# A change to a kernel

A Trainium2 kernel in raw Bass. Each change is traced through the code before it is run; then its result is given, and at the end why.

## The inputs

From the reference program:

~~~python
kernel_name = 'mk_macaron_d1_jaxref_r8_b28879'
_drawn_inputs = setup_inputs
def setup_inputs(seed: int=0):
    np.random.seed(seed)
    _w = jnp.asarray
    def _L0_attn_setup():
        import jax, jax.numpy as jnp
        import numpy as np
        D_MODEL = 256
        D_HEAD = 128
        N_HEADS = 16
        D_LATENT = 64
        B = 2
        S = 256
        key = jax.random.key(seed)
        ks = jax.random.split(key, 6)
        sc = 0.02
        return {'x': jax.random.normal(ks[0], (B, S, D_MODEL), jnp.float32), 'W_down': jax.random.normal(ks[1], (D_LATENT, D_MODEL), jnp.float32) * sc, 'W_uk': jax.random.normal(ks[2], (N_HEADS * D_HEAD, D_LATENT), jnp.float32) * sc, 'W_uv': jax.random.normal(ks[3], (N_HEADS * D_HEAD, D_LATENT), jnp.float32) * sc, 'W_q': jax.random.normal(ks[4], (N_HEADS * D_HEAD, D_MODEL), jnp.float32) * sc, 'W_o': jax.random.normal(ks[5], (D_MODEL, N_HEADS * D_HEAD), jnp.float32) * sc}
    _L0_attn_in = _L0_attn_setup()
    def _L0_ffn_setup():
        import jax, jax.numpy as jnp
        import numpy as np
        import math
        NUM_EXPERTS = 12
        TOP_K = 2
        CAP_FACTOR = 1.25
        key = jax.random.key(seed)
        k0, k1, k2, k3, k4 = jax.random.split(key, 5)
        B, S, H, F = (4, 512, 256, 32)
        hidden_states = jax.random.normal(k0, (B, S, H), jnp.float32)
        gate_w = jax.random.normal(k1, (NUM_EXPERTS, H), jnp.float32) * 0.02
        w1 = jax.random.normal(k2, (NUM_EXPERTS, F, H), jnp.float32) * 0.02
        w2 = jax.random.normal(k3, (NUM_EXPERTS, H, F), jnp.float32) * 0.02
        w3 = jax.random.normal(k4, (NUM_EXPERTS, F, H), jnp.float32) * 0.02
        return dict(hidden_states=hidden_states, gate_w=gate_w, w1=w1, w2=w2, w3=w3)
    _L0_ffn_in = _L0_ffn_setup()
    _d = {'L0_attn_x': _L0_attn_in['x'], 'L0_attn_W_down': _L0_attn_in['W_down'], 'L0_attn_W_uk': _L0_attn_in['W_uk'], 'L0_attn_W_uv': _L0_attn_in['W_uv'], 'L0_attn_W_q': _L0_attn_in['W_q'], 'L0_attn_W_o': _L0_attn_in['W_o'], 'L0_ffn_gate_w': _L0_ffn_in['gate_w'], 'L0_ffn_w1': _L0_ffn_in['w1'], 'L0_ffn_w2': _L0_ffn_in['w2'], 'L0_ffn_w3': _L0_ffn_in['w3']}
    _x0 = _d['L0_attn_x']
    _d['L0_attn_x'] = jax.random.normal(jax.random.fold_in(jax.random.key(seed), 1), (2, 512, 256), dtype=_x0.dtype)
    del _x0
    return _d
def setup_inputs(seed=0):
    import zlib
    import numpy as np
    out = dict(_drawn_inputs(seed))
    spreads = {}
    factors = {'L0_attn_W_down': 7.206,
     'L0_attn_W_uk': 8.0,
     'L0_attn_W_uv': 6.324,
     'L0_attn_W_q': 8.0,
     'L0_attn_W_o': 6.436,
     'L0_ffn_gate_w': 8.0,
     'L0_ffn_w1': 8.0,
     'L0_ffn_w2': 8.0,
     'L0_ffn_w3': 8.0}
    for name, (base, spread) in spreads.items():
        noise = np.random.default_rng([zlib.crc32(name.encode()), seed]).standard_normal(out[name].shape)
        drawn = base * np.exp(spread * noise) if base else spread * noise
        out[name] = jnp.asarray(drawn.astype(out[name].dtype))
    for name, factor in factors.items():
        out[name] = (out[name] * factor).astype(out[name].dtype)
    return out
~~~

## The kernel

This version passes the check below. Parts that the changes do not touch are left out, as marked.

~~~python
import concourse.bass as bass
from concourse import mybir
from contextlib import ExitStack
def bass_macaron_moe_mla_moe(
    nc: bass.Bass,
    x_in: bass.AP,
    W_down: bass.AP,
    W_uk: bass.AP,
    W_uv: bass.AP,
    W_q: bass.AP,
    W_o: bass.AP,
    gate_w: bass.AP,
    w1: bass.AP,
    w2: bass.AP,
    w3: bass.AP,
    out: bass.AP,
):
    F32 = mybir.dt.float32
    BF16 = mybir.dt.bfloat16
    FP16 = mybir.dt.float16
    I32 = mybir.dt.int32
    ALU = mybir.AluOpType
    ACT = mybir.ActivationFunctionType
    AX = mybir.AxisListType
    P = 128
    B, SEQ, D = x_in.shape
    T = B * SEQ
    NB = T // P
    SB = SEQ // P
    DC = D // P
    HALF = T // 2
    HB = HALF // P
    E, F, _ = w1.shape
    EF = E * F
    FC = EF // P
    EPC = P // F
    CAP = -(-T * 5 // (E * 4))
    LAT = W_down.shape[0]
    H = W_uk.shape[0] // P
    NP = H // 2
    SCALE = 1.0 / float(P) ** 0.5
    EPS = 1e-5
    HUGE = 1.5e38
    HEAD_UNITS = [[(0, 2, 0), (0, 0, 3 * P)], [(0, 3, 0)], [(0, 1, 0), (1, 1, 2 * P)],
                  [(1, 2, 0), (1, 0, 3 * P)], [(1, 3, 0)]]
    HU = len(HEAD_UNITS)
    UNITS = 2 * HU
    LAST_UNIT = [2, 4]
    SCORE_BANK = [0, 1, 7, 2, 0, 1, 2, 0, 1, 7]
    HELD_BY = [-3, -2, -1, -4, 0, 1, 3, 4, 5, None]
    Y_BANK = [0, 1, 2, 3, 4, 6, 0, 1]
    OUT_BANK = [2, 0, 1, 7, 3, 2, 5, 4]
# ... lines 53 to 55 left out
    with ctx:
        def sb(name, shape, dt):
            return ctx.enter_context(nc.sbuf_tensor(name, shape, dt))
        def sem(name):
            return ctx.enter_context(nc.semaphore(name))
        ident = sb("ident", [P, P], F32)
        identb = sb("identb", [P, P], BF16)
        tri = sb("tri", [P, P], BF16)
# ... lines 64 to 66 left out
        rank = sb("rank", [P, NB, E], F32)
        sel = sb("sel", [P, FC, P], BF16)
        X = sb("X", [P, NB, D], F32)
        xn = sb("xn", [P, NB, D], F32)
# ... lines 71 to 78 left out
        ffn_buf = sb("ffn_buf", [P, 4, T], F32)
        g = ffn_buf[:, 0:FC, :]
        h1c = ffn_buf[:, FC, :].rearrange("p (b n) -> p b n", b=2)
        cT = sb("cT", [P, NP, 2, NB, P], BF16)
        cT_flat = cT[:, :, :, :, :].rearrange("p i a n t -> p (i a n t)")
        taken = [0]
        def within_cT(size, dt):
            at = taken[0]
            taken[0] += size * (2 if dt == F32 else 1)
            assert taken[0] <= NP * 2 * NB * P
            piece = cT_flat[:, at:taken[0]]
            return piece.bitcast(F32) if dt == F32 else piece
        hT_hi = within_cT(FC * T, BF16).rearrange("p (j t) -> p j t", j=FC)
        hT_lo = within_cT(FC * T, BF16).rearrange("p (j t) -> p j t", j=FC)
        lg = sb("lg", [P, NB, E], F32)
        eq = sb("eq", [P, NB, E], F32)
# ... lines 95 to 104 left out
        wgtT = sb("wgtT", [P, T], BF16)
        w1n = within_cT(FC * D, F32).rearrange("p (j d) -> p j d", j=FC)
        w3n = within_cT(FC * D, F32).rearrange("p (j d) -> p j d", j=FC)
        w2n = within_cT(DC * EF, F32).rearrange("p (c f) -> p c f", c=DC)
        gaten = sb("gaten", [E, D], F32)
        wdn = sb("wdn", [LAT, D], F32)
        gateT = sb("gateT", [P, DC, E], F32)
        gate_rest = sb("gate_rest", [P, DC, E], F32)
        gate_parts = sb("gate_parts", [P, DC, 3, E], BF16)
        w1T = [sb("w1T_hi", [P, DC, EF], BF16), sb("w1T_lo", [P, DC, EF], BF16)]
        w3T = [sb("w3T_hi", [P, DC, EF], BF16), sb("w3T_lo", [P, DC, EF], BF16)]
        w2T = [sb("w2T_hi", [P, FC, D], BF16), sb("w2T_lo", [P, FC, D], BF16)]
        wdT = [sb("wdT_hi", [P, DC, 2, LAT], BF16), sb("wdT_lo", [P, DC, 2, LAT], BF16)]
        wuk = within_cT(H * LAT, F32).rearrange("p (h l) -> p h l", h=H)
# ... lines 119 to 141 left out
        bank = [ctx.enter_context(nc.psum_tensor(f"bank{i}", [P, 512], F32)) for i in range(8)]
        ld = {n: sem(f"ld_{n}") for n in ("x0", "x1", "gate", "w1", "w3", "w2", "wd", "wq", "wuk", "wuv", "wo")}
        sel_rows = sem("sel_rows")
        ones_ready = sem("ones_ready")
# ... lines 146 to 172 left out
        x_added = [sem(f"x_added{i}") for i in range(3)]
        w_ps = sem("w_ps")
        w_hi = sem("w_hi")
        w_lo = sem("w_lo")
        gate_step = sem("gate_step")
        m_ps = sem("m_ps")
# ... lines 179 to 216 left out
        def weight_splits():
            for n, wT in enumerate((w1T, w3T)):
                for c in range(DC):
                    yield bank[2 * n + c][:, 0:EF], [t[:, c, :] for t in wT]
            yield bank[4][:, 0:2 * D], [t[:, 0:2, :].rearrange("p j d -> p (j d)") for t in w2T]
            yield bank[5][:, 0:D], [t[:, 2, :] for t in w2T]
            src = bank[5][:, D:D + DC * LAT].rearrange("p (c l) -> p c l", c=DC)
            yield src.unsqueeze(2).to_broadcast([P, DC, 2, LAT]), [t[:, :, :, :] for t in wdT]
        N_W = 2 * DC + 3
        GATE_AT = D + DC * LAT
        def tokens(t):
            return slice(t * HALF, (t + 1) * HALF)
        def blk(n):
            return slice(n * P, (n + 1) * P)
        def beyond(i, j):
            return isinstance(i, int) and i * UNITS + j >= NP * UNITS
        @block.sync
        def _(sp):
            sp.dma_start(X[:, 0:HB // 2, :], x_d[:, 0:HB // 2, :]).then_inc(ld["x0"], 16)
            sp.dma_start(w3n[:, :, :], w3.rearrange("e f d -> (e f) d").rearrange("(j p) d -> p j d", p=P)).then_inc(ld["w3"], 16)
            sp.dma_start(gaten[:, :], gate_w).then_inc(ld["gate"], 16)
            for c in range(DC):
                sp.dma_start(w2n[:, c, :].rearrange("p (e f) -> p e f", e=E),
                             w2[:, blk(c), :].rearrange("e p f -> p e f")).then_inc(ld["w2"], 16)
            sp.dma_start(wdn[:, :], W_down).then_inc(ld["wd"], 16)
            sp.dma_start(wq, W_q.rearrange("(h p) d -> p h d", p=P)).then_inc(ld["wq"], 16)
            sp.dma_start(wuk[:, :, :], W_uk.rearrange("(h p) l -> p h l", p=P)).then_inc(ld["wuk"], 16)
            sp.dma_start(wo, W_o.rearrange("(c p) n -> p c n", p=P)).then_inc(ld["wo"], 16)
            sp.dma_start(wuv[:, :, :], W_uv.rearrange("(h p) l -> p h l", p=P)).then_inc(ld["wuv"], 16)
            sp.wait_ge(woT_hi, 8)
            def transpose_context(i, first, until, done):
                for part, c in enumerate((c_hi, c_lo)):
                    sp.dma_start_transpose(cT[:, i, part, first:until, :],
                                           c[:, i, first:until, :].rearrange("p n c -> p (n c)")).then_inc(done, 16)
# ... lines 251 to 271 left out
        def _(pool):
            nc.gpsimd.memset(onesb[:, :], 1.0).then_inc(ones_ready, 1)
            nc.gpsimd.memset(ident[:, :], 0.0)
            nc.gpsimd.memset(tri[:, :], 1.0)
            nc.gpsimd.memset(maskneg[:, :], 0.0)
# ... lines 277 to 280 left out
            pool.wait_ge(const_step, 1)
            nc.gpsimd.affine_select(out=ident[:, :], in_=ident[:, :], compare_op=ALU.not_equal, fill=1.0,
                                    base=0, pattern=[[-1, P]], channel_multiplier=1)
            nc.gpsimd.affine_select(out=tri[:, :], in_=tri[:, :], compare_op=ALU.is_ge, fill=0.0,
# ... lines 285 to 288 left out
            nc.gpsimd.affine_select(out=sel[:, :, :], in_=sel[:, :, :], compare_op=ALU.not_equal, fill=1.0,
                                    base=0, pattern=[[EPC, FC], [1, EPC], [0, F]], channel_multiplier=-1).then_inc(const_step, 1)
            pool.wait_ge(const_step, 2)
            nc.gpsimd.tensor_copy(identb[:, :], ident[:, :])
            for row in range(1, 4):
                if row > 1:
                    pool.wait_ge(sel_rows, row - 1)
                nc.gpsimd.affine_select(out=sel[:, :, :], in_=sel[:, :, :], compare_op=ALU.not_equal, fill=1.0, base=row * E,
                                        pattern=[[EPC, FC], [1, EPC], [0, F]], channel_multiplier=-1).then_inc(sel_rows, 1)
            def ffn(L):
                for c in range(DC):
                    pool.wait_ge(xT_32[L], c + 1)
                    nc.gpsimd.tensor_tensor(xT_lo[:, c, tokens(0)], xT[:, c, :], xT_hi[:, c, tokens(0)],
                                            ALU.subtract).then_inc(xTlo_ready[2 * L], 1)
                if L == 0:
                    pool.wait_ge(w_lo, N_W + 1)
                    nc.gpsimd.tensor_copy(gate_parts[:, :, 0, :], gateT[:, :, :]).then_inc(gate_step, 1)
                    pool.wait_ge(gate_step, 1)
                    nc.gpsimd.tensor_tensor(gate_rest[:, :, :], gateT[:, :, :], gate_parts[:, :, 0, :], ALU.subtract).then_inc(gate_step, 1)
                    pool.wait_ge(gate_step, 2)
                    nc.gpsimd.tensor_copy(gate_parts[:, :, 1, :], gate_rest[:, :, :]).then_inc(gate_step, 1)
                    pool.wait_ge(gate_step, 3)
                    nc.gpsimd.tensor_tensor(gate_parts[:, :, 2, :], gate_rest[:, :, :], gate_parts[:, :, 1, :], ALU.subtract).then_inc(gate_step, 1)
                for s in (0, 1, 3):
                    t, j = divmod(s, FC)
                    pool.wait_ge(hThi_ready[L], s + 1)
                    nc.gpsimd.tensor_tensor(hT_lo[:, j, tokens(t)], g[:, j, tokens(t)], hT_hi[:, j, tokens(t)],
                                            ALU.subtract).then_inc(hTlo_pool[L], 1)
            ffn(0)
            pool.wait_ge(hTlo_dve[0], 3)
            pool.wait_ge(ld["wuv"], 16)
            nc.gpsimd.tensor_copy(wuv_hl[0][:, :, :], wuv[:, :, :]).then_inc(wuv_hi, 1)
            pool.wait_ge(wuv_hi, 1)
            nc.gpsimd.tensor_tensor(wuv_hl[1][:, :, :], wuv[:, :, :], wuv_hl[0][:, :, :], ALU.subtract).then_inc(wuv_lo, 1)
            pool.wait_ge(n_hi, 4)
            def divide_context(i, side):
                for b in range(B):
                    of_head = slice(LAT * side, LAT * (side + 1))
                    pool.wait_ge(rsum_ready, i * (2 * B) + (side * B + b + 1))
                    pool.wait_ge(ctx_free, i * (2 * B) + (side * B + B + b + 1))
                    nc.gpsimd.tensor_tensor(cst[:, b, :, :], craw[:, b, :, :],
                                            rsum[:, b, :].unsqueeze(2).to_broadcast([P, SB, LAT]), ALU.mult).then_inc(cst_ready, 1)
                    pool.wait_ge(cst_ready, i * (2 * B) + (side * B + b + 1))
                    hi, lo = (c[:, bass.ds(i, 1), SB * b:SB * (b + 1), of_head].rearrange("p i n l -> p (i n) l") for c in (c_hi, c_lo))
                    nc.gpsimd.tensor_copy(hi, cst[:, b, :, :]).then_inc(chi_ready, 1)
                    pool.wait_ge(chi_ready, i * (2 * B) + (side * B + b + 1))
                    nc.gpsimd.tensor_tensor(lo, cst[:, b, :, :], hi, ALU.subtract).then_inc(clo_ready, 1)
# ... lines 336 to 341 left out
        def _(act):
            act.dma_start(X[:, HB // 2:HB, :], x_d[:, HB // 2:HB, :]).then_inc(ld["x0"], 16)
            act.dma_start(w1n[:, :, :], w1.rearrange("e f d -> (e f) d").rearrange("(j p) d -> p j d", p=P)).then_inc(ld["w1"], 16)
            act.dma_start(X[:, HB:NB, :], x_d[:, HB:NB, :]).then_inc(ld["x1"], 16)
            def layernorm_std(i, t):
                act.wait_ge(var_ready[i], t + 1)
                half = slice(t * HB, (t + 1) * HB)
                nc.scalar.activation(std[:, half], ve[:, half], ACT.Sqrt).then_inc(std_ready[i], 1)
            def split_xT(L, t):
                for c in range(DC):
                    act.wait_ge(xT_ps[2 * L], DC * t + c + 1)
                    nc.scalar.copy(xT_hi[:, c, tokens(t)], bank[6 - 2 * t + c][:, :]).then_inc(xThi_ready[2 * L], 1)
                if t == 0:
                    for c in range(DC):
                        nc.scalar.copy(xT[:, c, :], bank[6 + c][:, :]).then_inc(xT_32[L], 1)
            def ffn(L):
                def copy_h1(s):
                    act.wait_ge(h_ps[L], s + 1)
                    if s >= 2:
                        act.wait_ge(z_ready[L], s - 1)
                    nc.scalar.copy(h1c[:, s % 2, :], bank[2 * (s % 2)][:, :]).then_inc(h1_ready[L], 1)
                def silu(s):
                    t, j = divmod(s, FC)
                    act.wait_ge(z_ready[L], s + 1)
                    nc.scalar.activation(g[:, j, tokens(t)], g[:, j, tokens(t)], ACT.Silu).then_inc(silu_ready[L], 1)
                def split_h(s):
                    t, j = divmod(s, FC)
                    act.wait_ge(hw_ready[L], s + 1)
                    nc.scalar.copy(hT_hi[:, j, tokens(t)], g[:, j, tokens(t)]).then_inc(hThi_ready[L], 1)
                copy_h1(0)
                split_xT(L, 1)
                copy_h1(1)
                silu(0)
                silu(1)
                act.wait_ge(dlt_ready[L], 1)
                nc.scalar.activation(share[:, 0, :], dlt[:, :], ACT.Tanh, scale=-0.5)
                nc.scalar.activation(share[:, 1, :], dlt[:, :], ACT.Tanh, scale=0.5).then_inc(share_ready[L], 1)
                copy_h1(2)
                copy_h1(3)
                silu(2)
                silu(3)
                split_h(0)
                split_h(1)
                copy_h1(4)
                silu(4)
                split_h(2)
                copy_h1(5)
                split_h(3)
                silu(5)
                for s in range(4, 2 * FC):
                    split_h(s)
            layernorm_std(0, 0)
            for k, (src, dst) in enumerate(weight_splits()):
                act.wait_ge(w_ps, N_W if k >= N_W - 2 else k + 1)
                nc.scalar.copy(dst[0], src).then_inc(w_hi, 1)
                if k == 2 * DC - 1:
                    split_xT(0, 0)
            layernorm_std(0, 1)
            ffn(0)
            layernorm_std(1, 0)
            for k in range(4):
                act.wait_ge(m_ps, k + 1)
                c, hg = divmod(k, 2)
                nc.scalar.activation(Mq[0][:, c, 8 * hg:8 * hg + 8, :].rearrange("p h l -> p (h l)"), bank[4 + k][:, :],
                                     ACT.Copy, scale=SCALE).then_inc(m_hi, 1)
                if k == 0:
                    layernorm_std(1, 1)
            for k in range(2 * DC):
                t, c = divmod(k, DC)
                act.wait_ge(xT_ps[1], k + 1)
                nc.scalar.copy(xT_hi[:, c, tokens(t)], bank[k][:, :]).then_inc(xThi_ready[1], 1)
            def split_woT(k):
                act.wait_ge(woT_ps, k + 1)
                nc.scalar.copy(woT[0][:, 2 * k:2 * k + 2, :].rearrange("p h d -> p (h d)"), bank[4 + k % 3][:, :]).then_inc(woT_hi, 1)
            def split_N(k):
                act.wait_ge(n_ps, k + 1)
                nc.scalar.copy(Nv[0][:, 2 * k:2 * k + 2, :].rearrange("p h d -> p (h d)"), bank[3 + k][:, :]).then_inc(n_hi, 1)
            def split_queries(i, t):
                if not isinstance(i, int):
                    act.wait_ge(u_moved[t], i * 64)
                act.wait_ge(u_ps, i * 2 + (t + 1))
                nc.scalar.copy(stage[:, 0, tokens(t)], bank[7][:, :]).then_inc(u_hi, 1)
            def exponent(i, j):
                u = j % UNITS
                act.wait_ge(max_ready, i * UNITS + (j + 1))
                for n, (b, q, at) in enumerate(HEAD_UNITS[u % HU]):
                    cols = slice(at, at + P * (q + 1))
                    last = nc.scalar.activation(prob[:, u % 2, cols], bank[SCORE_BANK[u]][:, cols], ACT.Exp,
                                                bias=nmax[:, u, n:n + 1])
                last.then_inc(prob_ready, 1)
            def split(i, j):
                act.wait_ge(pT_ps, i * UNITS + (j + 1))
                nc.scalar.copy(pT_hi[:, j % 2, :], bank[3 + j % 2][:, :]).then_inc(pThi_ready, 1)
            def attention_step(i, j, queries=True):
                if not beyond(i, j + 3):
                    exponent(i, j + 3)
                if queries and j in (1, 3):
                    split_queries(i + 1, j // 2)
                if not beyond(i, j + 2):
                    split(i, j + 2)
# ... lines 442 to 465 left out
            def split_last_context(b):
                act.wait_ge(ctx_free, (H - 1) * B + B + b + 1)
                nc.scalar.copy(c_hi[:, NP - 1, SB * b:SB * (b + 1), LAT:2 * LAT], cst[:, b, :, :]).then_inc(chi_last, 1)
            split_last_context(0)
            split_last_context(1)
            layernorm_std(2, 0)
            split_xT(1, 0)
            layernorm_std(2, 1)
            ffn(1)
        @block.vector
        def _(dve):
            steps = [0]
            def link(ins):
                steps[0] += 1
                ins.then_inc(dve_step, 1)
                dve.wait_ge(dve_step, steps[0])
            def variances(i, t):
                half = range(HB * t, HB * (t + 1))
                if i == 0:
                    dve.wait_ge(ld[f"x{t}"], 16 * (2 - t))
                for n in half:
                    nc.vector.bn_stats(st[:, n, :], X[:, n, :]).then_inc(st_ready, 1)
                aggregate(i, t)
            def statistics(k, n, waited):
                dve.wait_ge(x_added[k], waited)
                nc.vector.bn_stats(st[:, bass.ds(n, 1), :].rearrange("p a s -> p (a s)"),
                                   X[:, bass.ds(n, 1), :].rearrange("p a d -> p (a d)")).then_inc(st_ready, 1)
            def aggregate(i, t):
                half = range(HB * t, HB * (t + 1))
                dve.wait_ge(st_ready, NB * i + HB * (t + 1))
                for n in half:
                    last = nc.vector.bn_aggr(mv[:, n, :], st[:, n, :])
                link(last)
                nc.vector.tensor_scalar_add(ve[:, HB * t:HB * (t + 1)], mv[:, HB * t:HB * (t + 1), 1], EPS).then_inc(var_ready[i], 1)
            def normalise_tokens(i, t):
                dve.wait_ge(std_ready[i], t + 1)
                link(nc.vector.reciprocal(rstd[:, HB * t:HB * (t + 1)], std[:, HB * t:HB * (t + 1)]))
                for n in range(HB * t, HB * (t + 1)):
                    nc.vector.tensor_scalar(xn[:, n, :], X[:, n, :], mv[:, n, 0:1], rstd[:, n:n + 1],
                                            ALU.subtract, ALU.mult).then_inc(xn_ready[i], 1)
            def split_xT(L):
                for c in range(DC):
                    dve.wait_ge(xThi_ready[2 * L], DC + c + 1)
                    nc.vector.tensor_tensor(xT_lo[:, c, tokens(1)], bank[4 + c][:, :], xT_hi[:, c, tokens(1)],
                                            ALU.subtract).then_inc(xTlo_ready[2 * L], 1)
            def split_weights(ks):
                for k, (src, dst) in enumerate(weight_splits()):
                    if k in ks:
                        dve.wait_ge(w_hi, N_W if k >= N_W - 2 else k + 1)
                        nc.vector.tensor_tensor(dst[1], src, dst[0], ALU.subtract).then_inc(w_lo, 1)
            def over_experts(v):
                return v.unsqueeze(2).to_broadcast([P, NB, E])
            def choose(L, src, k):
                link(nc.vector.reduce_max(top[:, k, :], src, AX.X))
                link(nc.vector.tensor_tensor(eq[:, :, :], src, over_experts(top[:, k, :]), ALU.is_equal))
                link(nc.vector.tensor_tensor(tb[:, :, :], eq[:, :, :], rank[:, :, :], ALU.mult))
                link(nc.vector.reduce_max(tr[:, k, :], tb[:, :, :], AX.X))
                nc.vector.tensor_tensor(chosen[:, k, :, :], tb[:, :, :], over_experts(tr[:, k, :]),
                                        ALU.is_equal).then_inc(chosen_ready[L], 1)
                dve.wait_ge(chosen_ready[L], k + 1)
            def ffn(L):
                def product(s):
                    t, j = divmod(s, FC)
                    dve.wait_ge(h1_ready[L], s + 1)
                    nc.vector.tensor_tensor(g[:, j, tokens(t)], h1c[:, s % 2, :], bank[2 * (s % 2) + 1][:, :],
                                            ALU.mult).then_inc(z_ready[L], 1)
                def weigh(s):
                    t, j = divmod(s, FC)
                    dve.wait_ge(wexp_ps[L], s + 1)
                    dve.wait_ge(silu_ready[L], s + 1)
                    nc.vector.tensor_tensor(g[:, j, tokens(t)], g[:, j, tokens(t)], bank[5 + 2 * (s % 2)][:, :],
                                            ALU.mult).then_inc(hw_ready[L], 1)
                def split_h(s):
                    t, j = divmod(s, FC)
                    dve.wait_ge(hThi_ready[L], s + 1)
                    nc.vector.tensor_tensor(hT_lo[:, j, tokens(t)], g[:, j, tokens(t)], hT_hi[:, j, tokens(t)],
                                            ALU.subtract).then_inc(hTlo_dve[L], 1)
# ... lines 543 to 556 left out
                link(nc.vector.scalar_tensor_tensor(
                    out=kept[:, :, :, :].rearrange("p s n e -> p (s n e)"), in0=bank[5][:, 0:2 * NB * E],
                    scalar=float(CAP), in1=chosen[:, :, :, :].rearrange("p s n e -> p (s n e)"),
                    op0=ALU.is_le, op1=ALU.mult))
                link(nc.vector.tensor_tensor(kept[:, :, :, :].rearrange("p s n e -> p (s n) e"),
                                             kept[:, :, :, :].rearrange("p s n e -> p (s n) e"),
                                             rw[:, :, :].rearrange("p s n -> p (s n)").unsqueeze(2).to_broadcast([P, 2 * NB, E]),
                                             ALU.mult))
                hi, lo = (wgt_hl[:, :, part * 2 * E:(part + 1) * 2 * E].rearrange("p n (s e) -> p s n e", s=2) for part in range(2))
                link(nc.vector.tensor_copy(hi, kept[:, :, :, :]))
                nc.vector.tensor_tensor(lo, kept[:, :, :, :], hi, ALU.subtract).then_inc(wgt_ready[L], 1)
                product(2)
                dve.wait_ge(wgtT_ps[L], 1)
                nc.vector.tensor_copy(wgtT[:, :], bank[6][:, :].bitcast(BF16)).then_inc(wgtT_ready[L], 1)
                product(3)
                weigh(0)
                weigh(1)
                product(4)
                weigh(2)
                weigh(3)
                split_h(2)
                product(5)
                weigh(4)
                weigh(5)
                split_h(4)
                split_h(5)
                for n in range(NB):
                    dve.wait_ge(y_ps[L], n + 1)
                    nc.vector.tensor_tensor(X[:, n, :], X[:, n, :], bank[Y_BANK[n]][:, 0:D], ALU.add).then_inc(x_added[2 * L], 1)
                    if L == 0:
                        if n > 0:
                            statistics(0, n - 1, n)
                        if n == HB:
                            aggregate(1, 0)
                        if n == 6:
                            normalise_tokens(1, 0)
            variances(0, 0)
            normalise_tokens(0, 0)
            split_weights(range(2 * DC))
            variances(0, 1)
            split_weights(range(2 * DC, N_W))
            nc.vector.tensor_copy(gateT[:, :, :], bank[5][:, GATE_AT:GATE_AT + DC * E].rearrange("p (c e) -> p c e", c=DC)).then_inc(w_lo, 1)
            normalise_tokens(0, 1)
            split_xT(0)
            dve.wait_ge(sel_rows, 3)
            ffn(0)
            statistics(0, NB - 1, NB)
            aggregate(1, 1)
            normalise_tokens(1, 1)
            for k in range(4):
                dve.wait_ge(m_hi, k + 1)
                c, hg = divmod(k, 2)
                hi, lo = (m[:, c, 8 * hg:8 * hg + 8, :].rearrange("p h l -> p (h l)") for m in Mq)
                nc.vector.scalar_tensor_tensor(out=lo, in0=bank[4 + k][:, :], scalar=SCALE, in1=hi,
                                               op0=ALU.mult, op1=ALU.subtract).then_inc(m_lo, 1)
            for k in range(2 * DC):
                t, c = divmod(k, DC)
                dve.wait_ge(xThi_ready[1], k + 1)
                nc.vector.tensor_tensor(xT_lo[:, c, tokens(t)], bank[k][:, :], xT_hi[:, c, tokens(t)],
                                        ALU.subtract).then_inc(xTlo_ready[1], 1)
            def split_woT(k):
                dve.wait_ge(woT_hi, k + 1)
                hi, lo = (w[:, 2 * k:2 * k + 2, :].rearrange("p h d -> p (h d)") for w in woT)
                nc.vector.tensor_tensor(lo, bank[4 + k % 3][:, :], hi, ALU.subtract).then_inc(woT_lo, 1)
            def split_N(k):
                dve.wait_ge(n_hi, k + 1)
                hi, lo = (m[:, 2 * k:2 * k + 2, :].rearrange("p h d -> p (h d)") for m in Nv)
                nc.vector.tensor_tensor(lo, bank[3 + k][:, :], hi, ALU.subtract).then_inc(n_lo, 1)
            def split_queries(i, t):
                dve.wait_ge(u_hi, i * 2 + (t + 1))
                nc.vector.tensor_tensor(stage[:, 1, tokens(t)], bank[7][:, :], stage[:, 0, tokens(t)],
                                        ALU.subtract).then_inc(u_lo, 1)
            def row_max(i, j):
                u = j % UNITS
                dve.wait_ge(s_ps, i * UNITS + (j + 1))
                parts = HEAD_UNITS[u % HU]
                src = bank[SCORE_BANK[u]]
                if len({q for _, q, _ in parts}) == 1:
                    last = nc.vector.tensor_reduce(nmax[:, u, 0:len(parts)], src[:, :].rearrange("p (a n) -> p a n", a=len(parts)),
                                                   AX.X, ALU.max, negate=True)
                else:
                    for n, (b, q, at) in enumerate(parts):
                        last = nc.vector.tensor_reduce(nmax[:, u, n:n + 1], src[:, at:at + P * (q + 1)], AX.X, ALU.max, negate=True)
                last.then_inc(max_ready, 1)
            def split(i, j):
                dve.wait_ge(pThi_ready, i * UNITS + (j + 1))
                nc.vector.tensor_tensor(pT_lo[:, j % 2, :], bank[3 + j % 2][:, :], pT_hi[:, j % 2, :],
                                        ALU.subtract).then_inc(pTlo_ready, 1)
            def take_context(i, side, b):
                src = bank[5 + b][:, 0:SB * (LAT + 1)].rearrange("p (q l) -> p q l", q=SB)
                dve.wait_ge(clo_ready, i * (2 * B) + (side * B + 1 + b))
                dve.wait_ge(ctx_ps, i * (2 * B) + (side * B + b + 1))
                nc.vector.reciprocal(rsum[:, b, :], src[:, :, LAT]).then_inc(rsum_ready, 1)
                nc.vector.tensor_copy(craw[:, b, :, :], src[:, :, 0:LAT]).then_inc(ctx_free, 1)
            def normalise_last(b):
                src = bank[5 + b][:, 0:SB * (LAT + 1)].rearrange("p (q l) -> p q l", q=SB)
                dve.wait_ge(clo_ready, (H - 1) * B + 1 + b)
                dve.wait_ge(ctx_ps, (H - 1) * B + b + 1)
                nc.vector.reciprocal(rsum[:, b, :], src[:, :, LAT]).then_inc(rsum_ready, 1)
                dve.wait_ge(rsum_ready, (H - 1) * B + b + 1)
                nc.vector.tensor_tensor(cst[:, b, :, :], src[:, :, 0:LAT],
                                        rsum[:, b, :].unsqueeze(2).to_broadcast([P, SB, LAT]), ALU.mult).then_inc(ctx_free, 1)
            def attention_step(i, j, queries=True):
                side, unit = divmod(j - 1, HU)
                if j and unit in LAST_UNIT:
                    take_context(i, side, LAST_UNIT.index(unit))
                if not beyond(i, j + 1):
                    split(i, j + 1)
                if not beyond(i, j + 4):
                    row_max(i, j + 4)
                if queries and j in (1, 3):
                    split_queries(i + 1, j // 2)
            for k in range(3):
# ... lines 670 to 691 left out
                    attention_step(i, j)
            for j in range(1, UNITS - 2):
                attention_step(NP - 1, j, queries=False)
            def split_last_context(b):
                dve.wait_ge(chi_last, b + 1)
                hi, lo = (c[:, NP - 1, SB * b:SB * (b + 1), LAT:2 * LAT] for c in (c_hi, c_lo))
                nc.vector.tensor_tensor(lo, cst[:, b, :, :], hi, ALU.subtract).then_inc(clo_last, 1)
            def add_attention(n):
                dve.wait_ge(attn_ps, n + 1)
                nc.vector.tensor_tensor(X[:, n, :], X[:, n, :], bank[OUT_BANK[n]][:, 0:D], ALU.add).then_inc(x_added[1], 1)
            normalise_last(0)
            split(NP - 1, UNITS - 1)
            split_last_context(0)
            normalise_last(1)
            split_last_context(1)
            for n in range(NB):
                add_attention(n)
                statistics(1, n, n + 1)
                if n == HB - 1:
                    aggregate(2, 0)
                if n == HB:
                    normalise_tokens(2, 0)
            aggregate(2, 1)
            normalise_tokens(2, 1)
            split_xT(1)
            ffn(1)
        @block.tensor
        def _(pe):
            mm = nc.tensor.matmul
            def split_product(dst, left, right, K, start=True, stop=True):
                terms = [(0, 0, k) for k in range(K)] + [(0, 1, k) for k in range(K)] + [(1, 0, k) for k in range(K)]
                for n, (a, b, k) in enumerate(terms):
                    last = mm(dst, left(k)[a], right(k)[b], start=start and n == 0, stop=stop and n == len(terms) - 1)
                return last
            def transpose_xn(i, t, banks):
                pe.wait_ge(xn_ready[i], HB * (t + 1))
                for c in range(DC):
                    for n in range(HB):
                        last = nc.tensor.transpose(bank[banks + c][:, blk(n)], xn[:, HB * t + n, blk(c)], ident[:, :])
                    last.then_inc(xT_ps[i], 1)
            def ffn(L):
                HIDDEN = [(0, n, w, k) for n in range(2) for w in range(2) for k in range(DC)]
                HI = len(HIDDEN)
                HIDDEN += [(1, n, 0, k) for n in range(2) for k in range(DC)]
                def hidden(s, first=0, until=len(HIDDEN)):
                    t, j = divmod(s, FC)
                    for m in range(first, until):
                        part, n, w, k = HIDDEN[m]
                        if m == 0:
                            pe.wait_ge(xThi_ready[2 * L], DC * (t + 1))
                            if s >= 2:
                                pe.wait_ge(z_ready[L], s - 1)
                        if m == HI:
                            pe.wait_ge(xTlo_ready[2 * L], DC * (t + 1))
                        last = mm(bank[2 * (s % 2) + n][:, :], (w1T, w3T)[n][w][:, k, blk(j)],
                                  (xT_hi, xT_lo)[part][:, k, tokens(t)],
                                  start=(part == 0 and w == 0 and k == 0), stop=(part == 1 and k == DC - 1))
                    if until == len(HIDDEN):
                        last.then_inc(h_ps[L], 1)
                def spread(s):
                    t, j = divmod(s, FC)
                    if s >= 2:
                        pe.wait_ge(hw_ready[L], s - 1)
                    mm(bank[5 + 2 * (s % 2)][:, :], sel[:, j, :], wgtT[:, tokens(t)], start=True, stop=True).then_inc(wexp_ps[L], 1)
                def logits(n):
                    if n % HB == 0:
                        pe.wait_ge(xTlo_ready[2 * L], DC * (n // HB + 1))
                    if n == 0:
                        pe.wait_ge(xT_32[L], DC)
                        pe.wait_ge(gate_step, 4)
                    dst = bank[6][:, n * 3 * E:(n + 1) * 3 * E]
                    parts = [gate_parts[:, c, :, :].rearrange("p r e -> p (r e)") for c in range(DC)]
                    mm(dst, xT_hi[:, 0, blk(n)], parts[0], start=True, stop=False)
                    for c in range(DC):
                        mm(dst[:, 0:2 * E], xT_lo[:, c, blk(n)], parts[c][:, 0:2 * E], start=False, stop=False)
                    for c in range(1, DC):
                        last = mm(dst, xT_hi[:, c, blk(n)], parts[c], start=False, stop=(c == DC - 1))
                    if n == NB - 1:
                        last.then_inc(lg_ps[L], 1)
                def second_half():
                    if L == 0:
                        pe.wait_ge(w_lo, N_W + 1)
                    else:
                        pe.wait_ge(x_added[1], NB)
                    transpose_xn(2 * L, 1, 4)
                FIRST, SECOND = (slice(k * NB * E, (k + 1) * NB * E) for k in range(2))
                def rank_within(k, start, stop):
                    pe.wait_ge(chosen_ready[L], k + 1)
                    dst = bank[5][:, (FIRST, SECOND)[k]]
                    picks = chosen[:, k, :, :].rearrange("p n e -> p (n e)")
                    mm(dst, tri[:, :], picks, start=start, stop=False)
                    for n in range(1, NB):
                        last = mm(dst[:, n * E:NB * E], onesb[:, :], picks[:, 0:(NB - n) * E], start=False, stop=stop and n == NB - 1)
                    return last
                def positions_of_first():
                    pe.wait_ge(chosen_ready[L], 1)
                    blank = wgt_hl[:, 0:3, P // 2:P]
                    mm(bank[5][:, 0:2 * NB * E].rearrange("p (n c) -> p n c", n=3), tri[:, :], blank, start=True, stop=False)
                    rank_within(0, False, False)
                    for n in range(NB):
                        mm(bank[5][:, SECOND].rearrange("p (n e) -> p n e", n=NB), onesb[:, :],
                           chosen[:, 0, n, :].unsqueeze(1).to_broadcast([P, NB, E]), start=False, stop=False)
                def positions():
                    rank_within(1, False, True).then_inc(pos_ps[L], 1)
                def transpose_weights():
                    pe.wait_ge(wgt_ready[L], 1)
                    for n in range(NB):
                        last = nc.tensor.transpose(bank[6][:, :].bitcast(BF16)[:, blk(n)], wgt_hl[:, n, :], identb[:, :])
                    last.then_inc(wgtT_ps[L], 1)
                if L == 0:
                    pe.wait_ge(w_lo, 2 * DC)
                hidden(0)
                hidden(1, 0, 6)
                second_half()
                hidden(1, 6)
                for n in range(NB):
                    logits(n)
                hidden(2)
                positions_of_first()
                hidden(3, 0, 6)
                positions()
                hidden(3, 6)
                transpose_weights()
                hidden(4, 0, 6)
                pe.wait_ge(wgtT_ready[L], 1)
                spread(0)
                spread(1)
                hidden(4, 6)
                hidden(5, 0, 4)
                spread(2)
                spread(3)
                hidden(5, 4)
                spread(4)
                for n in range(NB):
                    t = n // HB
                    if n == 1:
                        spread(5)
                    if n == 2:
                        pe.wait_ge(z_ready[L], 2 * FC)
                    pe.wait_ge(hThi_ready[L], FC * (t + 1))
                    if n >= 6:
                        pe.wait_ge(x_added[2 * L], n - 5)
                    for part, wparts in ((0, (0, 1)), (1, (0,))):
                        if part:
                            pe.wait_ge(hTlo_pool[L], (2, 3)[t])
                            pe.wait_ge(hTlo_dve[L], (1, 3)[t])
                        for w in wparts:
                            for k in range(FC):
                                last = mm(bank[Y_BANK[n]][:, 0:D], (hT_hi, hT_lo)[part][:, k, blk(n)], w2T[w][:, k, :],
                                          start=(part == 0 and w == 0 and k == 0), stop=(part == 1 and k == FC - 1))
                    last.then_inc(y_ps[L], 1)
            pe.wait_ge(ones_ready, 1)
            for _ in range(12):
                mm(bank[7][:, :], onesb[:, :], onesb[:, :].unsqueeze(1).to_broadcast([P, 512 // P, P]), start=True, stop=True)
            pe.wait_ge(const_step, 2)
            for n, (wn, key) in enumerate(((w1n, "w1"), (w3n, "w3"))):
                pe.wait_ge(ld[key], 16)
                for c in range(DC):
                    for j in range(FC):
                        last = nc.tensor.transpose(bank[2 * n + c][:, blk(j)], wn[:, j, blk(c)], ident[:, :])
                    last.then_inc(w_ps, 1)
            transpose_xn(0, 0, 6)
            pe.wait_ge(ld["w2"], 16 * DC)
            for j in range(FC):
                for c in range(DC):
                    at = (j % 2) * D + c * P
                    last = nc.tensor.transpose(bank[4 + j // 2][:, at:at + P], w2n[:, c, blk(j)], ident[:, :])
                if j >= 1:
                    last.then_inc(w_ps, 1)
            pe.wait_ge(ld["gate"], 16)
            pe.wait_ge(ld["wd"], 16)
            for c in range(DC):
                nc.tensor.transpose(bank[5][:, GATE_AT + c * E:GATE_AT + (c + 1) * E], gaten[:, blk(c)], ident[0:E, 0:E])
            for c in range(DC):
                last = nc.tensor.transpose(bank[5][:, D + c * LAT:D + (c + 1) * LAT], wdn[:, blk(c)], ident[0:LAT, 0:LAT])
            last.then_inc(w_ps, 1)
            ffn(0)
            pe.wait_ge(ld["wq"], 16)
            pe.wait_ge(ld["wuk"], 16)
            for k in range(4):
                c, hg = divmod(k, 2)
                if 4 + k in Y_BANK:
                    pe.wait_ge(x_added[0], Y_BANK.index(4 + k) + 1)
                for h in range(8):
                    last = mm(bank[4 + k][:, LAT * h:LAT * (h + 1)], wq[:, 8 * hg + h, blk(c)], wuk[:, 8 * hg + h, :], start=True, stop=True)
                last.then_inc(m_ps, 1)
            pe.wait_ge(x_added[0], NB)
            for t in range(2):
                transpose_xn(1, t, DC * t)
            pe.wait_ge(ld["wo"], 16)
            def transpose_W_o(k):
                if k < 3:
                    pe.wait_ge(m_lo, k + 1)
                else:
                    pe.wait_ge(woT_lo, k - 2)
                for h in range(2):
                    for c in range(DC):
                        at = D * h + P * c
                        last = nc.tensor.transpose(bank[4 + k % 3][:, at:at + P], wo[:, c, blk(2 * k + h)], ident[:, :])
                last.then_inc(woT_ps, 1)
            def queries(i, t):
                if not (isinstance(i, int) and t == 0):
                    pe.wait_ge(u_lo, i * 2 + t)
                split_product(bank[7][:, :],
                              lambda k: [m[:, k, bass.ds(i * 2, 2), :].rearrange("p h l -> p (h l)") for m in Mq],
                              lambda k: [xT_hi[:, k, tokens(t)], xT_lo[:, k, tokens(t)]], DC).then_inc(u_ps, 1)
            def scores(i, j):
                u = j % UNITS
                first_use = {0: 0, 2: 1}
                if u in first_use:
                    pe.wait_ge(u_moved[first_use[u]], i * 64 + 64 * (j // UNITS + 1))
                if HELD_BY[u] is None:
                    if not (isinstance(i, int) and i == NP - 1):
                        pe.wait_ge(u_lo, i * 2 + 4)
                else:
                    held = HELD_BY[u] + j - u
                    if not (isinstance(i, int) and i * UNITS + held < 0):
                        pe.wait_ge(prob_ready, i * UNITS + (held + 1))
                dst = bank[SCORE_BANK[u]]
                for n, (b, q, at) in enumerate(HEAD_UNITS[u % HU]):
                    cols = slice(at, at + P * (q + 1))
                    keys = slice(SEQ * b, SEQ * b + P * (q + 1))
                    queries_of = uc[:, i * 2 + j // HU, SEQ * b + P * q:SEQ * b + P * (q + 1)]
# ... lines 915 to 918 left out
            def transposes(i, j):
                pe.wait_ge(prob_ready, i * UNITS + (j + 1))
                if not (isinstance(i, int) and i == 0 and j < 2):
                    pe.wait_ge(pTlo_ready, i * UNITS + (j - 1))
                for k in range(SB):
                    last = nc.tensor.transpose(bank[3 + j % 2][:, blk(k)], prob[:, j % 2, blk(k)], ident[:, :])
                last.then_inc(pT_ps, 1)
            def context(i, j):
# ... lines 927 to 929 left out
                pe.wait_ge(pTlo_ready, i * UNITS + (j + 1))
                for b, q, at in HEAD_UNITS[unit]:
                    dst = bank[5 + b][:, q * (LAT + 1):(q + 1) * (LAT + 1)]
                    for k in range(q + 1):
                        n = SB * b + k
                        p_hi, p_lo = (p[:, j % 2, at + P * k:at + P * (k + 1)] for p in (pT_hi, pT_lo))
                        mm(dst, p_hi, lat[:, n, 0:LAT + 1], start=(k == 0), stop=False)
                        mm(dst[:, 0:LAT], p_hi, lat[:, n, LAT + 1:2 * LAT + 1], start=False, stop=False)
# ... lines 938 to 940 left out
            def attention_step(i, j, with_queries=True):
                if with_queries and j in (1, 3):
                    queries(i + 1, j // 2)
                if not beyond(i, j + 4):
                    scores(i, j + 4)
                context(i, j)
                if not beyond(i, j + 2):
                    transposes(i, j + 2)
# ... lines 949 to 961 left out
            for n in range(NB):
                last = split_product(bank[2][:, LAT * n:LAT * (n + 1)],
                                     lambda k: [xT_hi[:, k, blk(n)], xT_lo[:, k, blk(n)]],
                                     lambda k: [w[:, k, 0, :] for w in wdT], DC)
            last.then_inc(lat_ps, 1)
# ... lines 967 to 986 left out
            TERMS = [(0, 0), (0, 1), (1, 0)]
            def project(n, first, until):
                for i in range(first, until):
                    for part, w in TERMS:
                        last = mm(bank[OUT_BANK[n]][:, 0:D], cT[:, i, part, n, :], Nv[w][:, i, :],
                                  start=(i == 0 and (part, w) == TERMS[0]), stop=(i == NP - 1 and (part, w) == TERMS[-1]))
                if until == NP:
                    last.then_inc(attn_ps, 1)
# ... lines 995 to 1012 left out
_INS = ['L0_attn_x', 'L0_attn_W_down', 'L0_attn_W_uk', 'L0_attn_W_uv', 'L0_attn_W_q', 'L0_attn_W_o',
        'L0_ffn_gate_w', 'L0_ffn_w1', 'L0_ffn_w2', 'L0_ffn_w3']
_OUTS = [((2, 512, 256), 'float32')]
def kernel(**inputs):
# ... lines 1017 to 1022 left out
    for name in _INS:
        a = _np.ascontiguousarray(inputs[name])
        arrays[f"in_{name}_dram"] = a
        args.append(nc.dram_tensor(f"in_{name}_dram", a.shape, _mybir.dt.from_np(a.dtype), kind="ExternalInput").ap())
    for i, (shape, dtype) in enumerate(_OUTS):
        dt = _mybir.dt.from_np(_np.dtype(dtype))
        args.append(nc.dram_tensor(f"out_{i}_dram", shape, dt, kind="ExternalOutput").ap())
# ... lines 1030 to 1034 left out
~~~

## The check

Each version is built for the chip and then run in the instruction-level simulator with its race detector on. The run must end, and the outputs must be finite and agree with the reference within bounds. A version can fail by a data race, a semaphore race, a deadlock, NaN or inf, wrong values, a read of memory that it has not written, or a refusal by the build. The simulator fills memory that was never written with NaN and refuses most reads of bytes that still belong to an earlier tile. The race detector takes semaphore waits and drains, with what follows from them, as order. Queue order serves between TensorE's matmuls and transposes, except in the row-tile case below; on another engine it does not order a compute instruction's write after an earlier compute instruction's read, whatever the distance. It also counts as data races, when nothing orders them, two engines on one PSUM bank and 32-partition quadrant, reads included; two matmuls from different row tiles of one tiling mode into one bank and quadrant; and two Pool instructions in which different Q7 cores both read or both write the same 16 partitions, the cores being counted from each operand's start partition. A wait on an engine's compute instruction covers its earlier compute instructions. Most reads of SBUF or PSUM bytes last written under another tensor's name are refused, padding included.

## Change 1, to the kernel above

~~~diff
--- before.py
+++ after.py
@@ -396,7 +396,7 @@
                 nc.scalar.copy(dst[0], src).then_inc(w_hi, 1)
                 if k == 2 * DC - 1:
                     split_xT(0, 0)
-            layernorm_std(0, 1)
+                    layernorm_std(0, 1)
             ffn(0)
             layernorm_std(1, 0)
             for k in range(4):
@@ -594,9 +594,9 @@
             normalise_tokens(0, 0)
             split_weights(range(2 * DC))
             variances(0, 1)
+            normalise_tokens(0, 1)
             split_weights(range(2 * DC, N_W))
             nc.vector.tensor_copy(gateT[:, :, :], bank[5][:, GATE_AT:GATE_AT + DC * E].rearrange("p (c e) -> p c e", c=DC)).then_inc(w_lo, 1)
-            normalise_tokens(0, 1)
             split_xT(0)
             dve.wait_ge(sel_rows, 3)
             ffn(0)
@@ -729,6 +729,21 @@
                     for n in range(HB):
                         last = nc.tensor.transpose(bank[banks + c][:, blk(n)], xn[:, HB * t + n, blk(c)], ident[:, :])
                     last.then_inc(xT_ps[i], 1)
+            def turn_other_weights():
+                pe.wait_ge(ld["w2"], 16 * DC)
+                for j in range(FC):
+                    for c in range(DC):
+                        at = (j % 2) * D + c * P
+                        last = nc.tensor.transpose(bank[4 + j // 2][:, at:at + P], w2n[:, c, blk(j)], ident[:, :])
+                    if j >= 1:
+                        last.then_inc(w_ps, 1)
+                pe.wait_ge(ld["gate"], 16)
+                pe.wait_ge(ld["wd"], 16)
+                for c in range(DC):
+                    nc.tensor.transpose(bank[5][:, GATE_AT + c * E:GATE_AT + (c + 1) * E], gaten[:, blk(c)], ident[0:E, 0:E])
+                for c in range(DC):
+                    last = nc.tensor.transpose(bank[5][:, D + c * LAT:D + (c + 1) * LAT], wdn[:, blk(c)], ident[0:LAT, 0:LAT])
+                last.then_inc(w_ps, 1)
             def ffn(L):
                 HIDDEN = [(0, n, w, k) for n in range(2) for w in range(2) for k in range(DC)]
                 HI = len(HIDDEN)
@@ -741,6 +756,11 @@
                             pe.wait_ge(xThi_ready[2 * L], DC * (t + 1))
                             if s >= 2:
                                 pe.wait_ge(z_ready[L], s - 1)
+                        if L == 0 and s == 0 and m < HI and k == 0:
+                            if (n, w) == (0, 0):
+                                pe.wait_ge(w_lo, DC)
+                            if n == 1:
+                                pe.wait_ge((w_hi, w_lo)[w], 2 * DC)
                         if m == HI:
                             pe.wait_ge(xTlo_ready[2 * L], DC * (t + 1))
                         last = mm(bank[2 * (s % 2) + n][:, :], (w1T, w3T)[n][w][:, k, blk(j)],
@@ -798,9 +818,10 @@
                     for n in range(NB):
                         last = nc.tensor.transpose(bank[6][:, :].bitcast(BF16)[:, blk(n)], wgt_hl[:, n, :], identb[:, :])
                     last.then_inc(wgtT_ps[L], 1)
+                hidden(0, 0, HI)
                 if L == 0:
-                    pe.wait_ge(w_lo, 2 * DC)
-                hidden(0)
+                    turn_other_weights()
+                hidden(0, HI)
                 hidden(1, 0, 6)
                 second_half()
                 hidden(1, 6)
@@ -851,20 +872,6 @@
                         last = nc.tensor.transpose(bank[2 * n + c][:, blk(j)], wn[:, j, blk(c)], ident[:, :])
                     last.then_inc(w_ps, 1)
             transpose_xn(0, 0, 6)
-            pe.wait_ge(ld["w2"], 16 * DC)
-            for j in range(FC):
-                for c in range(DC):
-                    at = (j % 2) * D + c * P
-                    last = nc.tensor.transpose(bank[4 + j // 2][:, at:at + P], w2n[:, c, blk(j)], ident[:, :])
-                if j >= 1:
-                    last.then_inc(w_ps, 1)
-            pe.wait_ge(ld["gate"], 16)
-            pe.wait_ge(ld["wd"], 16)
-            for c in range(DC):
-                nc.tensor.transpose(bank[5][:, GATE_AT + c * E:GATE_AT + (c + 1) * E], gaten[:, blk(c)], ident[0:E, 0:E])
-            for c in range(DC):
-                last = nc.tensor.transpose(bank[5][:, D + c * LAT:D + (c + 1) * LAT], wdn[:, blk(c)], ident[0:LAT, 0:LAT])
-            last.then_inc(w_ps, 1)
             ffn(0)
             pe.wait_ge(ld["wq"], 16)
             pe.wait_ge(ld["wuk"], 16)
~~~

### Trace

1. The hunks, in the diff's order.
   - ACT: `layernorm_std(0, 1)` moves into the weight loop at `k == 2 * DC - 1`. It touches `var_ready[0]`, `std`, `ve`, `std_ready[0]`.
   - DVE: `normalise_tokens(0, 1)` moves ahead of the weight splits 4 to 6. It touches `std_ready[0]`, `rstd`, `xn[:, 4:8]`, `xn_ready[0]`, `dve_step`.
   - PE: `turn_other_weights()` is defined, using banks 4 and 5, `w2n`, `gaten`, `wdn`, `w_ps`.
   - PE `hidden`: for L=0, s=0 there are new waits on `w_lo` and `w_hi`.
   - PE: the wait `w_lo >= 2 * DC` is removed. `hidden(0)` is split into `hidden(0, 0, HI)` and `hidden(0, HI)`, with the new function between them for L=0.
   - PE: the inline transposes before `ffn(0)` are removed.

2. Constants. D=256, so DC=2. E=12 and F=32 give EF=384 and FC=3. T=1024 gives NB=8, HB=4 and halves of 512 tokens. N_W=7. HI=2·2·2=8 and `len(HIDDEN)`=8+4=12. `weight_splits` yields k=0,1 (w1, banks 0,1), k=2,3 (w3, banks 2,3), k=4 (bank 4), k=5 and k=6 (bank 5).

3. ACT order after hunk 1: std for half 0; copies k=0..3 waiting `w_ps` 1..4; `split_xT(0, 0)`; `layernorm_std(0, 1)`; then k=4 waiting `w_ps >= 5` and k=5,6 waiting 7. Can ACT stall at `act.wait_ge(var_ready[i], t + 1)`, which is value 2? DVE reaches `variances(0, 1)` after `split_weights(range(4))`, which waits for `w_hi` 1..4. ACT has issued those four copies already. `variances(0, 1)` then waits for `ld["x1"]` at 16, and ACT issued that DMA at its start. No cycle.

4. DVE order after hunk 2: `variances(0, 1)`, then `std_ready[0] >= 2`, then the reciprocal, four `tensor_scalar`, and the splits waiting `w_hi` 5 and 7. ACT increments `std_ready` to 2 before it waits for `w_ps` 5, so this wait needs nothing from the later PE transposes. Had the ACT call stayed behind the loop, DVE would only be late, since `w_hi` comes from ACT and does not need DVE's splits 4 to 6.

5. Data of the moved DVE code. `link` raises `steps[0]` in Python order, so each `dve_step` wait names its own increment. The `mv` values of half 1 were linked before `ve`. `rstd[:, 4:8]` is read after the linked reciprocal. `xn[:, 4:8]` has no earlier reader: the first transpose reads blocks 0 to 3. `xn_ready[0]` still goes to 4 and then 8, from DVE alone.

6. PE up to the first hidden matmul: w1 and w3 transposes take `w_ps` to 4, and `transpose_xn(0, 0, 6)` fills banks 6 and 7 and takes `xT_ps[0]` to 2. At m=0 the waits are `xThi_ready[0] >= 2` and `w_lo >= 2`. The first is met by `split_xT(0, 0)`, which needs `w_ps` 4 and `xT_ps` 2, both already issued. The second is met by DVE splits k=0,1. Neither depends on `w_ps` 5.

7. Does the smaller wait, 2 in place of 4, free what s=0 overwrites? The destination is `bank[2 * (s % 2) + n]`, so banks 0 and 1. These held the w1 transposes. DVE's k=0 and k=1 reads end by `w_lo` 2, and DVE itself waited `w_hi` 1 and 2, so ACT's reads are covered too. Banks 2 and 3, which DVE may still be reading, are not written by s=0.

8. Operands of s=0, part 0.
   - m=0,1 (n=0, w=0) read `w1T[0]`, written by ACT k=0,1. They are covered by `w_lo` 2 through DVE's waits, and again by `xThi_ready` 2, which ACT raises after k=3.
   - m=2,3 read `w1T[1]`, covered by `w_lo` 2.
   - m=4 waits `w_hi >= 4`, m=5 follows it; both read `w3T[0]`, complete at 4.
   - m=6 waits `w_lo >= 4` before `w3T[1]`.
   
   Each semaphore has one incrementing engine in the printed lines and only rises, so the waits of PE, DVE and Pool cannot be met by unrelated increments.

9. The split call. `hidden(0, 0, 8)` has `until` 8, not 12, so no `h_ps`. `hidden(0, 8)` starts at m=8=HI, so the `xTlo_ready[2 * L]` wait fires, and m=11 gives the single increment. For L=1 no new wait applies and the two calls run back to back as the old one did.

10. Groups left open. Banks 0 and 1 hold partial sums while `turn_other_weights` runs. Can a transpose there clear their bits? The Trainium skill's PSUM page confines the clearing to the 2 KiB bank written. The transposes write only banks 4 and 5. Part 1 then accumulates with `start` false onto intact bits in banks 0 and 1.

11. Moved transposes. j=0,1 go to bank 4 and j=1 gives `w_ps` 5. j=2 goes to bank 5, `w_ps` 6. The gate and W_down pieces finish bank 5 and give 7: gate at columns 384 to 407, W_down at 256 to 383. ACT reads bank 4 at 5 while PE writes bank 5, and bank 5 only at 7. DVE k=5,6 waits `w_hi` 7, so ACT has left bank 5. The gateT copy follows on DVE, after the same wait. `w2n` has its own piece of `cT`; `gaten` and `wdn` have their own buffers, each guarded by its `ld` wait inside the function. The `hT` pieces do not overlap `w2n`.

12. Next PE steps. `hidden(0, 8)` needs `xTlo_ready[0]` 2, from Pool after `xT_32[0]` 1 and 2, which ACT raises in `split_xT(0, 0)`. Pool does this before its own `w_lo` 8 wait. `hidden(1, 0, 6)` writes banks 2 and 3, whose readers k=2,3 ended by `w_lo` 4, seen by PE at m=6. The removed wait's protection for s=1 and later is thus kept.

13. `second_half()` waits `w_lo >= 8`, which follows all reads of banks 4 and 5, and `xn_ready[0]` 8. DVE gets there after `w_ps` 7, which PE issued first. ACT then takes `h_ps` 1, copies `h1c`, and `split_xT(0, 1)` waits `xT_ps[0]` 4. DVE `split_xT(0)` follows. No loop among PE, ACT, DVE and Pool appears. Logits reuse bank 6 only after `xT_32` 2, as printed.

14. Legality: the moved operands, dtypes and banks are those of the old block, and no memory is added. The omitted lines of the kernel cannot be checked.

15. Weighing. The riskiest new access is the early write of banks 0 and 1 with only `w_lo` 2 required; `pe.wait_ge(w_lo, DC)` closes it, and `(w_hi, w_lo)[w]` at `2 * DC` closes the w3 operands. The likeliest deadlock, ACT against PE around `w_ps` 5, is closed because everything part 0 needs is issued before that wait. No fault was found; the forecast is a pass.

Verdict before the run: it passes the check (chance of passing: 95 in 100).

### Result

The version passed the check. It also gave the right result on a Trainium2 chip.

## Why change 1 passed

A near version failed with a data race:

~~~text
PsumBankConflict: PSUM bank conflict (core 0): PE WRITE(bank0) and the earlier DVE READ(bank0) both use PSUM bank 0, partitions 0-31, and nothing orders them: the earlier instruction is DVE instruction #15 and engine PE is only synchronized with DVE instructions through #14.
Prior Instruction I-705 : DVE TensorTensor wait:S[w_hi]>=1 out=[dt.bfloat16@w1T_lo_set:[[768, 128], [1, 384]]] in=[dt.float32@bank0_set:[[512, 128], [1, 384]], dt.bfloat16@w1T_hi_set:[[768, 128], [1, 384]]] op=AluOpType.subtract  update:S[w_lo]++1
[cut]
~~~

From that version to this one:

~~~diff
--- before.py
+++ after.py
@@ -758,5 +758,8 @@
                                 pe.wait_ge(z_ready[L], s - 1)
                         if L == 0 and s == 0 and m < HI and k == 0:
-                            pe.wait_ge((w_hi, w_lo)[w], DC * (n + 1))
+                            if (n, w) == (0, 0):
+                                pe.wait_ge(w_lo, DC)
+                            if n == 1:
+                                pe.wait_ge((w_hi, w_lo)[w], 2 * DC)
                         if m == HI:
                             pe.wait_ge(xTlo_ready[2 * L], DC * (t + 1))
~~~

The weak point is the first matmul of `hidden(0, 0, HI)`. It writes `bank[0]`, where ACT and then DVE still read the turned w1. DVE's subtraction waits for `w_hi` and raises `w_lo`, so of these two only `w_lo` shows that the bank is free. `pe.wait_ge(w_lo, DC)` asks for 2, after both w1 subtractions. `xThi_ready[0]` speaks for ACT alone.

In the near version the wait at n=0, w=0 was `w_hi >= 2`. Its wait on `w_lo >= 2` came only at m=2, after two matmuls had written bank 0. The message names that pair: a PE write of bank 0 against the DVE TensorTensor that waits `w_hi >= 1`, reads bank 0 and raises `w_lo`, with PE synchronized only through the DVE instruction before it. The n=1 waits have the same values in both versions. Bank 1 is first written at m=4, after `w_lo` 2 in either one.

The rule that two engines on one bank and quadrant need an order is in the message; the Trainium skill's PSUM page states the hazard for the chip too.

The moved transposes write only banks 4 and 5, so they clear no bits of the open sums in banks 0 and 1. `split_xT(0, 0)` and `layernorm_std(0, 1)` come before ACT's wait for `w_ps` 5, so no cycle forms.

The trace in hindsight. The forecast was right. Step 7 decided it, with step 15 naming the same wait; the near version's message confirms the hazard. Step 8's "Each semaphore has one incrementing engine in the printed lines" is false as worded: `xTlo_ready[0]` is raised by Pool twice and by DVE twice. It does no harm. DVE's increments need `xThi_ready[0]` at 3, which ACT reaches after `copy_h1(0)`, hence after PE's wait for `xTlo_ready[0]` at 2. The passing run settles the deadlock doubts of steps 3, 4, 12 and 13. The correct chip result agrees with step 10 on the open sums. Step 14 notes the left-out lines.

To carry over. When matmuls are moved ahead of a wait that covered a whole chain of readers, check for each PSUM bank that a wait ahead of the first write covers its last reader, directly or through another engine's wait, here the wait on DVE's `w_lo`; here a wait on the operand's producer, `w_hi`, does not free the bank.
